# Adding the ninth map's product to the output with an accumulating DMA from the GpSimd queue, with the fold and final semaphores merged

A Trainium2 kernel in raw Bass, reviewed for correctness before it was run.

## The reference

~~~python
import numpy as np
import jax
import jax.numpy as jnp
def _softmax(x, axis=-1):
    return jax.nn.softmax(x, axis=axis)
def _gelu(x):
    return jax.nn.gelu(x, approximate=True)
def _silu(x):
    return jax.nn.silu(x)
def _sigmoid(x):
    return jax.nn.sigmoid(x)
def _layernorm(x, axis=-1, eps=1e-5):
    m = jnp.mean(x, axis=axis, keepdims=True)
    v = jnp.var(x, axis=axis, keepdims=True)
    return (x - m) / jnp.sqrt(v + eps)
def _scatter_add(tgt, idx, src, axis=0):
    return tgt.at[idx].add(src)
def _segment_sum(src, seg, n):
    return jax.ops.segment_sum(src, seg, n)
kernel_name = 'mk_conv_preact_d1_conv_nchw256_efd0a5'
def setup_inputs(seed: int = 0):
    np.random.seed(seed)
    _w = jnp.asarray
    def _rec_inputs():
        import jax
        import jax.numpy as jnp
        _gk = jax.random.key(seed)
        x = -0.0003957 + 1 * jax.random.normal(jax.random.fold_in(_gk, 1), (16, 256, 56, 56), jnp.float32)
        return x
    x = _rec_inputs()
    def _L0_conv_setup():
        import jax, jax.numpy as jnp
        import numpy as np
        OFFSETS8 = ((0, 1), (0, -1), (1, 0), (-1, 0), (1, 1), (1, -1), (-1, 1), (-1, -1))
        DIRS = 8
        key = jax.random.key(seed)
        k1, k2, k3, k4 = jax.random.split(key, 4)
        B, C, H, W = (16, 256, 56, 56)
        x = jax.random.normal(k1, (B, C, H, W), dtype=jnp.float32)
        dw_weight = jax.random.normal(k2, (C, 1, 3, 3), dtype=jnp.float32) * 0.1
        pw_weight = jax.random.normal(k3, (DIRS * C, C), dtype=jnp.float32) * 0.05
        pw_bias = jax.random.normal(k4, (DIRS * C,), dtype=jnp.float32) * 0.01
        return {'x': x, 'dw_weight': dw_weight, 'pw_weight': pw_weight, 'pw_bias': pw_bias}
    _L0_conv_all = _L0_conv_setup()
    _L0_conv_in = {k: v for k, v in _L0_conv_all.items() if k in ('dw_weight', 'pw_weight', 'pw_bias', )}
    del _L0_conv_all
    return {
        "x": x,
        "L0_conv_dw_weight": _L0_conv_in["dw_weight"],
        "L0_conv_pw_weight": _L0_conv_in["pw_weight"],
        "L0_conv_pw_bias": _L0_conv_in["pw_bias"],
    }
def reference(x, L0_conv_dw_weight, L0_conv_pw_weight, L0_conv_pw_bias):
    import jax
    import jax.numpy as jnp
    def _L0_conv_ref(x, dw_weight, pw_weight, pw_bias):
        import jax, jax.numpy as jnp
        import numpy as np
        OFFSETS8 = ((0, 1), (0, -1), (1, 0), (-1, 0), (1, 1), (1, -1), (-1, 1), (-1, -1))
        DIRS = 8
        B, C, H, W = x.shape
        h = jax.lax.conv_general_dilated(x, dw_weight, window_strides=(1, 1), padding=((1, 1), (1, 1)), dimension_numbers=('NCHW', 'OIHW', 'NCHW'), feature_group_count=C)
        h = jax.nn.gelu(h, approximate=False)
        maps = jnp.einsum('bchw,oc->bohw', h, pw_weight) + pw_bias[None, :, None, None]
        maps = maps.reshape(B, DIRS, C, H, W)
        out = jnp.zeros_like(x)
        for i, (dx, dy) in enumerate(OFFSETS8):
            diff = jnp.roll(x, shift=(dy, dx), axis=(-2, -1)) - x
            out = out + maps[:, i] * diff
        return out
    def _gn(v, G=32, eps=1e-5):
        B_, C_, H_, W_ = v.shape
        g = v.reshape(B_, G, C_ // G, H_, W_)
        m = jnp.mean(g, axis=(2, 3, 4), keepdims=True)
        s = jnp.var(g, axis=(2, 3, 4), keepdims=True)
        return ((g - m) / jnp.sqrt(s + eps)).reshape(v.shape)
    def _ln_c(v, eps=1e-6):
        m = jnp.mean(v, axis=1, keepdims=True)
        s = jnp.var(v, axis=1, keepdims=True)
        return (v - m) / jnp.sqrt(s + eps)
    def _ln_t(v, eps=1e-5):
        m = jnp.mean(v, axis=-1, keepdims=True)
        s = jnp.var(v, axis=-1, keepdims=True)
        return (v - m) / jnp.sqrt(s + eps)
    def _to_tokens(v):
        B_, C_, H_, W_ = v.shape
        return v.reshape(B_, C_, H_ * W_).transpose(0, 2, 1)
    def _from_tokens(t, like):
        B_, C_, H_, W_ = like.shape
        return t.transpose(0, 2, 1).reshape(B_, C_, H_, W_)
    x = x + _L0_conv_ref(_gn(x), L0_conv_dw_weight, L0_conv_pw_weight, L0_conv_pw_bias)
    return x
_drawn_inputs = setup_inputs
def setup_inputs(seed=0):
    import zlib
    import numpy as np
    out = dict(_drawn_inputs(seed))
    spreads = {}
    factors = {}
    for name, (base, spread) in spreads.items():
        noise = np.random.default_rng([zlib.crc32(name.encode()), seed]).standard_normal(out[name].shape)
        drawn = base * np.exp(spread * noise) if base else spread * noise
        out[name] = jnp.asarray(drawn.astype(out[name].dtype))
    for name, factor in factors.items():
        out[name] = (out[name] * factor).astype(out[name].dtype)
    return out
~~~

## The kernel before

This version passed the check below.

~~~python
import concourse.bass as bass
from concourse import mybir
from contextlib import ExitStack
def preact_directional_conv(nc, x, pw_t, pw_b, dw, out):
    F32, F32R = mybir.dt.float32, mybir.dt.float32r
    ALU, ACT, AX = mybir.AluOpType, mybir.ActivationFunctionType, mybir.AxisListType
    P = 128
    B, C, H, W = x.shape
    HALVES = C // P
    DIRS = 8
    ROWS = 8
    TILES = H // ROWS
    PX = ROWS * W
    HP, WP = H + 2, W + 2
    TR = ROWS + 2
    PLANE = HP * WP
    GROUP = 8
    EPS = 1e-5
    STEPS = 2 * TILES
    BODIES = B // 2
    BANK = 512
    SLICES = 2
    SROWS = H // SLICES
    PAIRS = ((0, 1, WP), (2, 3, 1), (4, 7, WP + 1), (6, 5, WP - 1))
    NP = len(PAIRS)
    MAPS = DIRS + 1
    UNITS = HALVES * NP + 1
    LAST = UNITS - 1
    ADDS = HALVES * (NP - 1)
    TAPS = 9
    CENTER = TAPS // 2
    TAPS_DVE = tuple(t for t in range(TAPS) if t != CENTER)
    NT = len(TAPS_DVE)
    UNITS_BODY = STEPS * UNITS
    MAP_GROUPS = 3
    CONV_BANK = 2 * MAP_GROUPS
    assert UNITS_BODY % MAP_GROUPS == 0
    GROUPS = [q % MAP_GROUPS for q in range(UNITS_BODY)]
    def last_user(q):
        p = q - 1
        while GROUPS[p % UNITS_BODY] != GROUPS[q]:
            p -= 1
        return p
    x_src = x.rearrange("b (g p) h w -> b g p h w", p=P)
    out_dst = out.rearrange("b (g p) h w -> b p g (h w)", p=P)
    ctx = ExitStack()
    with ctx:
        def sb(name, shape, dt=F32):
            return ctx.enter_context(nc.sbuf_tensor(name, shape, dt))
        def sem(name):
            return ctx.enter_context(nc.semaphore(name))
        def window(base, dims):
            return bass.AP(base.tensor, base.offset, [list(base.ap[0])] + [list(d) for d in dims])
        xpad_t = [sb(f"xpad{i}", [P, HALVES * PLANE]) for i in range(2)]
        xpad = [t[:].rearrange("p (g r c) -> p g r c", g=HALVES, c=WP) for t in xpad_t]
        xn = [sb(f"xn{i}", [P, HALVES, TR, WP]) for i in range(2)]
        hid = [sb(f"hid{i}", [P, HALVES, PX]) for i in range(2)]
        hhi = [sb(f"hhi{i}", [P, HALVES, PX], F32R) for i in range(2)]
        hlo = [sb(f"hlo{i}", [P, HALVES, PX], F32R) for i in range(2)]
        acc = [sb(f"acc{i}", [P, HALVES, 2, PX]) for i in range(2)]
        products = sb("products", [P, ADDS + 1, 2, PX])
        assert (ADDS + 1) * 2 * PX >= HALVES * H * W
        first = products[:].rearrange("p a s x -> p (a s x)")[:, 0:HALVES * H * W]
        first = first.rearrange("p (g c r w) -> p g c r w", g=HALVES, c=SLICES, w=W)
        outb = [sb(f"outb{i}", [P, HALVES, PX]) for i in range(2)]
        w_raw = xpad_t[1][:, 0:HALVES * MAPS * C].rearrange("p (k m) -> p k m", k=HALVES)
        w_dirs, w_ninth = slice(0, DIRS * C), slice(DIRS * C, MAPS * C)
        w_hi = sb("w_hi", [P, HALVES, MAPS * C], F32R)
        w_lo = sb("w_lo", [P, HALVES, MAPS * C], F32R)
        dw_f = sb("dw_f", [P, HALVES, 9])
        pb_f = sb("pb_f", [P, HALVES, MAPS])
        zeros = sb("zeros", [P, HALVES, 1, WP])
        neg_half = sb("neg_half", [P, HALVES])
        ones = sb("ones", [P, HALVES])
        squares_out = sb("squares_out", [P, SROWS, W])
        part_sums = sb("part_sums", [P, HALVES, SLICES])
        part_neg = sb("part_neg", [P, HALVES, SLICES])
        part_sq = sb("part_sq", [P, HALVES, SLICES])
        neg_mean_c = sb("neg_mean_c", [P, HALVES])
        moments = sb("moments", [P, 32])
        mom_t = sb("mom_t", [P, 32])
        sums = sb("sums", [P, 4])
        mean_t = sb("mean_t", [P, 32])
        dev_t = sb("dev_t", [P, 32])
        devs_t = sb("devs_t", [P, 32])
        mean_b = sb("mean_b", [P, 32])
        devs_b = sb("devs_b", [P, 32])
        var_eps = sb("var_eps", [P, HALVES])
        neg_mean = sb("neg_mean", [P, HALVES])
        rstd = [sb(f"rstd{i}", [P, HALVES]) for i in range(2)]
        shift = [sb(f"shift{i}", [P, HALVES]) for i in range(2)]
        bias = [sb(f"bias{i}", [P, HALVES, MAPS]) for i in range(2)]
        psum = ctx.enter_context(nc.psum_tensor("psum", [P, 8, BANK], F32))
        def rows_of(par, g, c):
            return xpad[par][:, g, 1 + c * SROWS:1 + (c + 1) * SROWS, 1:W + 1]
        conv = psum[:, CONV_BANK:CONV_BANK + HALVES, 0:PX]
        def maps(q):
            b = 2 * GROUPS[q % UNITS_BODY]
            return psum[:, b:b + 2, 0:PX]
        def unit_map(u, side):
            if u == LAST:
                return DIRS, side
            return PAIRS[u % NP][side], u // NP
        weights_in = sem("weights_in")
        small_in = sem("small_in")
        first_in = [[sem(f"first_in{g}{c}") for c in range(SLICES)] for g in range(HALVES)]
        x_in = [[sem(f"x_in{i}{g}") for g in range(HALVES)] for i in range(2)]
        out_sent = [sem(f"out_sent{i}") for i in range(2)]
        consts = sem("consts")
        pb_sum = sem("pb_sum")
        w_hi_s = sem("w_hi_s")
        w_lo_s = sem("w_lo_s")
        ninth_s = sem("ninth_s")
        first_s = sem("first_s")
        measure = sem("measure")
        stat = sem("stat")
        scales = sem("scales")
        wraps = sem("wraps")
        xn_s = sem("xn_s")
        start_s = sem("start_s")
        tap_s = sem("tap_s")
        gelu_s = sem("gelu_s")
        hhi_s = sem("hhi_s")
        hlo_s = sem("hlo_s")
        maps_s = sem("maps_s")
        biased_s = sem("biased_s")
        prod_s = sem("prod_s")
        added_s = sem("added_s")
        fold_s = sem("fold_s")
        final_s = sem("final_s")
        PROD0, ADD0, FOLD0, FINAL0, SENT0 = UNITS, ADDS, 2, 2, 16
        MEASURES = 2 * HALVES * SLICES + HALVES
        STAT = 14
        SCALES = 4
        CONSTS = 6
        NINTH = DIRS + 2
        HALF_STEPS = 2 * SLICES + 1
        GELU_AT, HHI_AT, NORM_AT, WRAP_AT = 1, 2, (3, 4), 7
        TAPS_FROM = 1
        SPLIT_H_AT, SCALES_AT = 3, 4
        STATS_AT = 4
        block = ctx.enter_context(nc.Block())
        def loop(engine, body):
            with engine.Fori(0, BODIES - 1) as i:
                body(i * STEPS, i * 2, False)
            body((BODIES - 1) * STEPS, (BODIES - 1) * 2, True)
        @block.sync
        def _(sp):
            def load_image(b, par):
                for g in range(HALVES):
                    sp.dma_start(xpad[par][:, g, 1:H + 1, 1:W + 1], x_src[b, g]).then_inc(x_in[par][g], 16)
            for g in range(HALVES):
                for c in range(SLICES):
                    sp.dma_start(first[:, g, c], x_src[0, g, :, c * SROWS:(c + 1) * SROWS, :]).then_inc(
                        first_in[g][c], 16)
            for par in range(2):
                sp.sem_inc(out_sent[par], SENT0)
            sp.dma_start(dw_f[:], dw.rearrange("(g p) t -> p g t", p=P)).then_inc(small_in, 16)
            sp.dma_start(pb_f[:, :, 0:DIRS], pw_b).then_inc(small_in, 16)
            sp.dma_start(w_raw[:, :, 0:DIRS * C], pw_t.rearrange("(k p) m -> p k m", p=P)).then_inc(weights_in, 16)
            sp.wait_ge(w_lo_s, 1)
            sp.wait_ge(ninth_s, NINTH)
            def body(n0, b0, last):
                for nl in range(STEPS):
                    t, par = nl % TILES, (nl // TILES) % 2
                    if t == 0 and not (last and nl):
                        sp.wait_ge(final_s, n0 + (nl + FINAL0))
                        load_image(b0 + par + 1, 1 - par)
                    sp.wait_ge(final_s, n0 + (nl + 1 + FINAL0))
                    sp.dma_start(out_dst[b0 + par, :, :, t * PX:(t + 1) * PX],
                                 outb[nl % 2][:]).then_inc(out_sent[nl % 2], 16)
            loop(sp, body)
            for par in range(2):
                sp.wait_ge(out_sent[par], 16 * B * TILES // 2 + SENT0)
        @block.gpsimd
        def _(pool):
            nc.gpsimd.memset(neg_half[:], -0.5).then_inc(consts, 1)
            nc.gpsimd.memset(ones[:], 1.0).then_inc(consts, 1)
            nc.gpsimd.memset(zeros[:], 0.0).then_inc(consts, 1)
            nc.gpsimd.memset(moments[:], 0.0).then_inc(consts, 1)
            for par in range(2):
                nc.gpsimd.memset(xn[par][:], 0.0).then_inc(consts, 1)
            pool.sem_inc(final_s, FINAL0)
            pool.sem_inc(fold_s, FOLD0)
            pool.sem_inc(added_s, ADD0)
            for c in range(SLICES):
                pool.wait_ge(first_in[0][c], 16)
                nc.gpsimd.tensor_copy(rows_of(0, 0, c), first[:, 0, c]).then_inc(x_in[0][0], 16 // SLICES)
            def norm_scales(j, par):
                pool.wait_ge(stat, j * STAT + STAT)
                nc.gpsimd.tensor_tensor(rstd[par][:], var_eps[:], neg_half[:], ALU.pow).then_inc(scales, 1)
                pool.wait_ge(scales, j * SCALES + 1)
                nc.gpsimd.tensor_tensor(shift[par][:], neg_mean[:], rstd[par][:], ALU.mult).then_inc(scales, 1)
                nc.gpsimd.tensor_tensor(bias[par][:], pb_f[:], window(rstd[par][:], [[1, HALVES], [0, MAPS]]),
                                        ALU.mult).then_inc(scales, 1)
                pool.wait_ge(scales, j * SCALES + 3)
                nc.gpsimd.tensor_tensor(bias[par][:, :, DIRS], bias[par][:, :, DIRS], ones[:],
                                        ALU.add).then_inc(scales, 1)
            def split_h(n, nl):
                par = nl % 2
                pool.wait_ge(hhi_s, n + 1)
                nc.gpsimd.tensor_tensor(hlo[par][:], hid[par][:], hhi[par][:].bitcast(F32),
                                        ALU.subtract).then_inc(hlo_s, 1)
            def add_pair(n0, nl, g, k):
                pool.wait_ge(prod_s, n0 * UNITS + (nl * UNITS + g * NP + k + 1 + PROD0))
                i = g * (NP - 1) + k - 1
                if k > 1:
                    pool.wait_ge(added_s, n0 * ADDS + (nl * ADDS + i + ADD0))
                a = acc[nl % 2][:, g]
                nc.gpsimd.tensor_tensor(a, a, products[:, i], ALU.add).then_inc(added_s, 1)
            def finish(n0, nl):
                n, a, o = n0 + nl, acc[nl % 2], outb[nl % 2]
                pool.wait_ge(added_s, n0 * ADDS + ((nl + 1) * ADDS + ADD0))
                pool.wait_ge(out_sent[nl % 2], n0 * 8 + (16 * (nl // 2) + SENT0))
                nc.gpsimd.tensor_tensor(o[:], a[:, :, 0, :], a[:, :, 1, :], ALU.add).then_inc(fold_s, 1)
                pool.wait_ge(fold_s, n + (1 + FOLD0))
                pool.wait_ge(prod_s, n0 * UNITS + ((nl + 1) * UNITS + PROD0))
                nc.gpsimd.tensor_tensor(o[:], o[:], products[:, ADDS], ALU.add).then_inc(final_s, 1)
            pool.wait_ge(consts, CONSTS)
            pool.wait_ge(pb_sum, 1)
            norm_scales(0, 0)
            pool.wait_ge(w_hi_s, 1)
            nc.gpsimd.tensor_tensor(w_lo[:, :, w_dirs], w_raw[:, :, w_dirs], w_hi[:, :, w_dirs].bitcast(F32),
                                    ALU.subtract).then_inc(w_lo_s, 1)
            w9 = w_raw[:, :, w_ninth]
            for d in range(1, DIRS):
                if d == DIRS // 2:
                    split_h(0, 0)
                pool.wait_ge(ninth_s, d)
                nc.gpsimd.tensor_tensor(w9, w9, w_raw[:, :, d * C:(d + 1) * C], ALU.subtract).then_inc(ninth_s, 1)
            pool.wait_ge(ninth_s, DIRS)
            nc.gpsimd.tensor_copy(w_hi[:, :, w_ninth], w9).then_inc(ninth_s, 1)
            pool.wait_ge(ninth_s, DIRS + 1)
            nc.gpsimd.tensor_tensor(w_lo[:, :, w_ninth], w9, w_hi[:, :, w_ninth].bitcast(F32),
                                    ALU.subtract).then_inc(ninth_s, 1)
            def body(n0, b0, last):
                for nl in range(STEPS):
                    t, par = nl % TILES, nl // TILES
                    for i in range(ADDS):
                        if i == SPLIT_H_AT and not (last and nl + 1 >= STEPS):
                            split_h(n0 + (nl + 1), nl + 1)
                        add_pair(n0, nl, i // (NP - 1), i % (NP - 1) + 1)
                        if i == SCALES_AT and t == 3 and not (last and par):
                            norm_scales(b0 + par + 1, 1 - par)
                    finish(n0, nl)
            loop(pool, body)
        @block.scalar
        def _(act):
            def wrap(b, par):
                for g in range(HALVES):
                    act.wait_ge(x_in[par][g], (b - par) * 8 + 16)
                v = xpad[par]
                nc.scalar.copy(v[:, :, 1:H + 1, 0:1], v[:, :, 1:H + 1, W:W + 1]).then_inc(wraps, 1)
                nc.scalar.copy(v[:, :, 1:H + 1, W + 1:WP], v[:, :, 1:H + 1, 1:2]).then_inc(wraps, 1)
                act.wait_ge(wraps, b * 4 + 2)
                nc.scalar.copy(v[:, :, 0:1, :], v[:, :, H:H + 1, :]).then_inc(wraps, 1)
                nc.scalar.copy(v[:, :, H + 1:HP, :], v[:, :, 1:2, :]).then_inc(wraps, 1)
            def slice_sum(rows, g, c):
                nc.scalar.activation(squares_out[:], rows, ACT.Copy,
                                     accum_out=part_sums[:, g, c:c + 1]).then_inc(measure, 1)
            def minus_mean(g):
                nc.scalar.activation(part_neg[:, g, :], part_sums[:, g, :], ACT.Copy, scale=-1.0 / (H * W),
                                     accum_out=neg_mean_c[:, g:g + 1]).then_inc(measure, 1)
            def slice_squares(rows, g, c):
                nc.scalar.activation(squares_out[:], rows, ACT.Square, bias=neg_mean_c[:, g:g + 1],
                                     accum_out=part_sq[:, g, c:c + 1]).then_inc(measure, 1)
            def measure_step(b, par, i):
                g, j = divmod(i, HALF_STEPS)
                if j == 0:
                    act.wait_ge(x_in[par][g], (b - par) * 8 + 16)
                if i:
                    act.wait_ge(measure, b * MEASURES + i)
                else:
                    act.wait_ge(stat, b * STAT)
                if j < SLICES:
                    slice_sum(rows_of(par, g, j), g, j)
                elif j == SLICES:
                    minus_mean(g)
                else:
                    slice_squares(rows_of(par, g, j - SLICES - 1), g, j - SLICES - 1)
            def measure_first():
                for i in range(HALF_STEPS):
                    if i < SLICES:
                        act.wait_ge(first_in[0][i], 16)
                    if i:
                        act.wait_ge(measure, i)
                    if i < SLICES:
                        slice_sum(first[:, 0, i], 0, i)
                    elif i == SLICES:
                        minus_mean(0)
                    else:
                        slice_squares(first[:, 0, i - SLICES - 1], 0, i - SLICES - 1)
                for c in range(SLICES):
                    act.wait_ge(first_in[1][c], 16)
                    nc.scalar.copy(rows_of(0, 1, c), first[:, 1, c]).then_inc(x_in[0][1], 16 // SLICES)
                act.wait_ge(first_s, SLICES + 2)
                act.wait_ge(measure, HALF_STEPS)
                slice_squares(first[:, 1, SLICES - 1], 1, SLICES - 1)
                act.sem_inc(measure, MEASURES - HALF_STEPS - 1)
            def normalise(nl, b, g):
                t, par, ip = nl % TILES, nl % 2, (nl // TILES) % 2
                r0, r1 = (1 if t == 0 else 0), (TR - 1 if t == TILES - 1 else TR)
                if g == 0 and t == 0:
                    nc.scalar.copy(xn[par][:, :, 0:1, :], zeros[:]).then_inc(xn_s, 1)
                    act.wait_ge(scales, b * SCALES + SCALES)
                if g == 0 and t == TILES - 1:
                    nc.scalar.copy(xn[par][:, :, TR - 1:TR, :], zeros[:]).then_inc(xn_s, 1)
                nc.scalar.activation(
                    xn[par][:, g, r0:r1, 1:W + 1], xpad[ip][:, g, t * ROWS + r0:t * ROWS + r1, 1:W + 1],
                    ACT.Identity, bias=shift[ip][:, g:g + 1], scale=rstd[ip][:, g:g + 1]).then_inc(xn_s, 1)
            def start_conv(n, nl, b, g):
                t, par = nl % TILES, nl % 2
                act.wait_ge(xn_s, b * (2 * TILES + 2) + (2 * t + g + 2 + (t == TILES - 1)))
                if nl >= 1 or not isinstance(n, int):
                    act.wait_ge(gelu_s, n)
                nc.scalar.activation(conv[:, g, :].rearrange("p (r c) -> p r c", c=W),
                                     xn[par][:, g, 1:1 + ROWS, 1:1 + W], ACT.Copy,
                                     scale=dw_f[:, g, CENTER:CENTER + 1]).then_inc(start_s, 1)
            def gelu(n, nl):
                act.wait_ge(tap_s, n * (2 * NT) + 2 * NT)
                nc.scalar.activation(hid[nl % 2][:], conv, ACT.Gelu).then_inc(gelu_s, 1)
            def split_h_hi(n, nl):
                act.wait_ge(gelu_s, n + 1)
                nc.scalar.copy(hhi[nl % 2][:], hid[nl % 2][:]).then_inc(hhi_s, 1)
            def add_bias(n0, nl, u):
                ip, q = (nl // TILES) % 2, nl * UNITS + u
                for side in range(2):
                    d, g = unit_map(u, side)
                    act.wait_ge(maps_s, n0 * (2 * UNITS) + (2 * q + side + 1))
                    m = maps(q)[:, side, :]
                    nc.scalar.activation(m, m, ACT.Identity, bias=bias[ip][:, g, d:d + 1],
                                         scale=rstd[ip][:, g:g + 1]).then_inc(biased_s, 1)
            MEASURE_AT = ((1, 0), (1, 3), (1, 6), (1, 8), (2, 1), (2, 4), (2, 7), (3, 0), (3, 2), (3, 4))
            assert len(MEASURE_AT) == MEASURES
            measure_first()
            wrap(0, 0)
            act.wait_ge(weights_in, 16)
            nc.scalar.activation(w_raw[:, :, w_ninth], w_raw[:, :, 0:C], ACT.Copy, scale=-1.0).then_inc(ninth_s, 1)
            act.wait_ge(consts, CONSTS)
            act.wait_ge(small_in, 32)
            for g in range(HALVES):
                normalise(0, 0, g)
                start_conv(0, 0, 0, g)
            for g in range(HALVES):
                normalise(1, 0, g)
            gelu(0, 0)
            for g in range(HALVES):
                start_conv(1, 1, 0, g)
            split_h_hi(0, 0)
            for g in range(HALVES):
                normalise(2, 0, g)
            def body(n0, b0, last):
                for nl in range(STEPS):
                    t, par, n = nl % TILES, nl // TILES, n0 + nl
                    more = lambda k: not (last and nl + k >= STEPS)
                    b2, b3 = b0 + (nl + 2) // TILES, b0 + (nl + 3) // TILES
                    for u in range(UNITS):
                        add_bias(n0, nl, u)
                        if (t, u) in MEASURE_AT and not (last and par):
                            measure_step(b0 + par + 1, 1 - par, MEASURE_AT.index((t, u)))
                        if u == GELU_AT and more(1):
                            gelu(n + 1, nl + 1)
                        if u == GELU_AT and more(2):
                            for g in range(HALVES):
                                start_conv(n + 2, nl + 2, b2, g)
                        if u == HHI_AT and more(1):
                            split_h_hi(n + 1, nl + 1)
                        for g in range(HALVES):
                            if u == NORM_AT[g] and more(3):
                                normalise(nl + 3, b3, g)
                        if u == WRAP_AT and t == 2 and not (last and par):
                            wrap(b0 + par + 1, 1 - par)
            loop(act, body)
        @block.vector
        def _(dve):
            def group_stats(b):
                done = [0]
                def then(ins):
                    ins.then_inc(stat, 1)
                    done[0] += 1
                def wait():
                    dve.wait_ge(stat, b * STAT + done[0])
                by8 = lambda v: v.rearrange("p (a e) -> p a e", e=GROUP)
                wide = lambda v: window(v, [[1, 32 // GROUP], [0, GROUP]])
                dve.wait_ge(measure, b * MEASURES + MEASURES)
                then(nc.vector.reduce_sum(sums[:, 0:HALVES], part_sq[:], axis=AX.X))
                then(nc.vector.tensor_scalar(moments[:, 0:3:2], neg_mean_c[:], -1.0, None, ALU.mult))
                wait()
                then(nc.vector.tensor_scalar(moments[:, 1:4:2], sums[:, 0:HALVES], 1.0 / (H * W), None, ALU.mult))
                wait()
                then(nc.vector.transpose(mom_t[:], moments[:]))
                wait()
                then(nc.vector.reduce_sum(sums[:], by8(mom_t[:]), axis=AX.X))
                wait()
                then(nc.vector.tensor_scalar(by8(mean_t[:]), wide(sums[:]), 1.0 / GROUP, None, ALU.mult))
                wait()
                then(nc.vector.tensor_tensor(dev_t[:], mom_t[:], mean_t[:], ALU.subtract))
                wait()
                then(nc.vector.tensor_tensor(dev_t[:], dev_t[:], dev_t[:], ALU.mult))
                wait()
                then(nc.vector.reduce_sum(sums[:], by8(dev_t[:]), axis=AX.X))
                wait()
                then(nc.vector.tensor_scalar(by8(devs_t[:]), wide(sums[:]), 1.0 / GROUP, None, ALU.mult))
                wait()
                then(nc.vector.transpose(mean_b[:], mean_t[:]))
                then(nc.vector.transpose(devs_b[:], devs_t[:]))
                wait()
                then(nc.vector.scalar_tensor_tensor(var_eps[:], mean_b[:, 1:4:2], EPS, devs_b[:, 0:3:2],
                                                    ALU.add, ALU.add))
                then(nc.vector.tensor_scalar(neg_mean[:], mean_b[:, 0:3:2], -1.0, None, ALU.mult))
            def multiply(n0, b, nl, u):
                t, ip, q = nl % TILES, (nl // TILES) % 2, nl * UNITS + u
                g, k = divmod(u, NP)
                if t == 0 and u == 0:
                    dve.wait_ge(wraps, b * 4 + 4)
                if u == 0:
                    dve.wait_ge(fold_s, n0 + (nl - 1 + FOLD0))
                if u == LAST:
                    dve.wait_ge(final_s, n0 + (nl + FINAL0))
                    to = products[:, ADDS]
                elif k == 0:
                    to = acc[nl % 2][:, g]
                else:
                    i = g * (NP - 1) + k - 1
                    dve.wait_ge(added_s, n0 * ADDS + (nl * ADDS + (i + 1 - ADDS) + ADD0))
                    to = products[:, i]
                at = (t * ROWS + 1) * WP + 1
                if u == LAST:
                    step = PLANE
                else:
                    at += g * PLANE - PAIRS[k][2]
                    step = 2 * PAIRS[k][2]
                dve.wait_ge(biased_s, n0 * (2 * UNITS) + (2 * q + 2))
                nc.vector.tensor_tensor(to.rearrange("p s (r c) -> p s r c", c=W),
                                        maps(q).rearrange("p s (r c) -> p s r c", c=W),
                                        window(xpad_t[ip][:, at:at + 1], [[step, 2], [WP, ROWS], [1, W]]),
                                        ALU.mult).then_inc(prod_s, 1)
            def tap(n, nl, g, j):
                ky, kx = divmod(TAPS_DVE[j], 3)
                if j == 0:
                    dve.wait_ge(start_s, n * 2 + (g + 1))
                else:
                    dve.wait_ge(tap_s, n * (2 * NT) + (2 * (j - 1) + g + 1))
                d = conv[:, g, :].rearrange("p (r c) -> p r c", c=W)
                nc.vector.scalar_tensor_tensor(
                    d, xn[nl % 2][:, g, ky:ky + ROWS, kx:kx + W], dw_f[:, g, TAPS_DVE[j]:TAPS_DVE[j] + 1],
                    d, ALU.mult, ALU.add).then_inc(tap_s, 1)
            def measure_first():
                centered = acc[0][:].rearrange("p g s x -> p (g s x)")[:, 0:SROWS * W]
                for c in range(SLICES):
                    dve.wait_ge(first_in[1][c], 16)
                    nc.vector.reduce_sum(part_sums[:, 1, c:c + 1], first[:, 1, c].rearrange("p r w -> p (r w)"),
                                         axis=AX.X).then_inc(first_s, 1)
                dve.wait_ge(first_s, SLICES)
                nc.vector.reduce_sum(sums[:, 0:1], part_sums[:, 1, :], axis=AX.X).then_inc(first_s, 1)
                dve.wait_ge(first_s, SLICES + 1)
                nc.vector.tensor_scalar(neg_mean_c[:, 1:2], sums[:, 0:1], -1.0 / (H * W), None,
                                        ALU.mult).then_inc(first_s, 1)
                for c in range(SLICES - 1):
                    dve.wait_ge(first_s, SLICES + 2 + 2 * c)
                    nc.vector.tensor_scalar(centered, first[:, 1, c].rearrange("p r w -> p (r w)"),
                                            neg_mean_c[:, 1:2], None, ALU.add).then_inc(first_s, 1)
                    dve.wait_ge(first_s, SLICES + 3 + 2 * c)
                    nc.vector.scalar_tensor_tensor(centered, centered, 1.0, centered, ALU.mult, ALU.mult,
                                                   accum_out=part_sq[:, 1, c:c + 1]).then_inc(first_s, 1)
            measure_first()
            dve.wait_ge(small_in, 32)
            nc.vector.reduce_sum(pb_f[:, :, DIRS], pb_f[:, :, 0:DIRS], axis=AX.X, negate=True).then_inc(pb_sum, 1)
            dve.wait_ge(first_s, SLICES + 2 + 2 * (SLICES - 1))
            dve.wait_ge(consts, CONSTS)
            group_stats(0)
            dve.wait_ge(weights_in, 16)
            nc.vector.tensor_copy(w_hi[:, :, w_dirs], w_raw[:, :, w_dirs]).then_inc(w_hi_s, 1)
            dve.sem_inc(prod_s, PROD0)
            for n in range(2):
                for j in range(NT):
                    for g in range(HALVES):
                        tap(n, n, g, j)
            def body(n0, b0, last):
                for nl in range(STEPS):
                    t, par, n = nl % TILES, nl // TILES, n0 + nl
                    for u in range(UNITS):
                        multiply(n0, b0 + par, nl, u)
                        if u >= TAPS_FROM and not (last and nl + 2 >= STEPS):
                            for g in range(HALVES):
                                tap(n + 2, nl + 2, g, u - TAPS_FROM)
                        if (t, u) == (3, STATS_AT) and not (last and par):
                            group_stats(b0 + par + 1)
            loop(dve, body)
        @block.tensor
        def _(pe):
            def make_maps(n0, nl, u):
                n, par, q = n0 + nl, nl % 2, nl * UNITS + u
                pe.wait_ge(prod_s, n0 * UNITS + (last_user(q) + 1 + PROD0))
                if u == 0:
                    pe.wait_ge(hhi_s, n + 1)
                if u == LAST:
                    pe.wait_ge(ninth_s, NINTH)
                for side in range(2):
                    d, g = unit_map(u, side)
                    col = d * C + g * P
                    steps = [(w, hhi, kk) for kk in range(HALVES) for w in (w_hi, w_lo)]
                    steps += [(w_hi, hlo, kk) for kk in range(HALVES)]
                    for s, (w, h, kk) in enumerate(steps):
                        if u == 0 and side == 0 and s == 2 * HALVES:
                            pe.wait_ge(hlo_s, n + 1)
                        last = nc.tensor.matmul(maps(q)[:, side, :], w[:, kk, col:col + P], h[par][:, kk, :],
                                                start=s == 0, stop=s == len(steps) - 1)
                    last.then_inc(maps_s, 1)
            pe.wait_ge(w_lo_s, 1)
            def body(n0, b0, last):
                for nl in range(STEPS):
                    for u in range(UNITS):
                        make_maps(n0, nl, u)
            loop(pe, body)
def kernel(x, L0_conv_dw_weight, L0_conv_pw_weight, L0_conv_pw_bias):
    import numpy as np
    import concourse.bacc as bacc
    from concourse.bass_utils import run_bass_kernel_spmd
    x = np.ascontiguousarray(x)
    arrays = {
        "x": x,
        "pw_t": np.ascontiguousarray(np.asarray(L0_conv_pw_weight).T),
        "pw_b": np.ascontiguousarray(np.asarray(L0_conv_pw_bias).reshape(8, -1, 128).transpose(2, 1, 0)),
        "dw": np.ascontiguousarray(L0_conv_dw_weight).reshape(x.shape[1], 9),
    }
    nc = bacc.Bacc("TRN2", target_bir_lowering=False, num_devices=1)
    args = {k: nc.dram_tensor(k, a.shape, mybir.dt.from_np(a.dtype), kind="ExternalInput").ap()
            for k, a in arrays.items()}
    out = nc.dram_tensor("out", x.shape, mybir.dt.float32, kind="ExternalOutput").ap()
    preact_directional_conv(nc, out=out, **args)
    r = run_bass_kernel_spmd(nc, [arrays], core_ids=[0])
    return r.results[0]["out"]
~~~

## The change

The change takes one elementwise add per step off GpSimd. The folded accumulator is stored to `out` as soon as it is ready, and the ninth product is then added in DRAM by a GpSimd DMA with `accum_op=ALU.add`. `products` gains a second ninth slot so that one can be sent while the next is computed, with `ninth_sent[i]` guarding reuse. `fold_s` is dropped because the fold is now the last operation on `outb` and can signal `final_s` itself.

~~~diff
--- before.py
+++ after.py
@@ -57,9 +57,9 @@
         hid = [sb(f"hid{i}", [P, HALVES, PX]) for i in range(2)]
         hhi = [sb(f"hhi{i}", [P, HALVES, PX], F32R) for i in range(2)]
         hlo = [sb(f"hlo{i}", [P, HALVES, PX], F32R) for i in range(2)]
         acc = [sb(f"acc{i}", [P, HALVES, 2, PX]) for i in range(2)]
-        products = sb("products", [P, ADDS + 1, 2, PX])
+        products = sb("products", [P, ADDS + 2, 2, PX])
         assert (ADDS + 1) * 2 * PX >= HALVES * H * W
         first = products[:].rearrange("p a s x -> p (a s x)")[:, 0:HALVES * H * W]
         first = first.rearrange("p (g c r w) -> p g c r w", g=HALVES, c=SLICES, w=W)
         outb = [sb(f"outb{i}", [P, HALVES, PX]) for i in range(2)]
@@ -125,11 +125,11 @@
         maps_s = sem("maps_s")
         biased_s = sem("biased_s")
         prod_s = sem("prod_s")
         added_s = sem("added_s")
-        fold_s = sem("fold_s")
         final_s = sem("final_s")
-        PROD0, ADD0, FOLD0, FINAL0, SENT0 = UNITS, ADDS, 2, 2, 16
+        ninth_sent = [sem(f"ninth_sent{i}") for i in range(2)]
+        PROD0, ADD0, FINAL0, SENT0 = UNITS, ADDS, 2, 16
         MEASURES = 2 * HALVES * SLICES + HALVES
         STAT = 14
         SCALES = 4
         CONSTS = 6
@@ -171,8 +171,9 @@
                                  outb[nl % 2][:]).then_inc(out_sent[nl % 2], 16)
             loop(sp, body)
             for par in range(2):
                 sp.wait_ge(out_sent[par], 16 * B * TILES // 2 + SENT0)
+                sp.wait_ge(ninth_sent[par], 16 * B * TILES // 2)
         @block.gpsimd
         def _(pool):
             nc.gpsimd.memset(neg_half[:], -0.5).then_inc(consts, 1)
             nc.gpsimd.memset(ones[:], 1.0).then_inc(consts, 1)
@@ -180,9 +181,8 @@
             nc.gpsimd.memset(moments[:], 0.0).then_inc(consts, 1)
             for par in range(2):
                 nc.gpsimd.memset(xn[par][:], 0.0).then_inc(consts, 1)
             pool.sem_inc(final_s, FINAL0)
-            pool.sem_inc(fold_s, FOLD0)
             pool.sem_inc(added_s, ADD0)
             for c in range(SLICES):
                 pool.wait_ge(first_in[0][c], 16)
                 nc.gpsimd.tensor_copy(rows_of(0, 0, c), first[:, 0, c]).then_inc(x_in[0][0], 16 // SLICES)
@@ -211,12 +211,15 @@
             def finish(n0, nl):
                 n, a, o = n0 + nl, acc[nl % 2], outb[nl % 2]
                 pool.wait_ge(added_s, n0 * ADDS + ((nl + 1) * ADDS + ADD0))
                 pool.wait_ge(out_sent[nl % 2], n0 * 8 + (16 * (nl // 2) + SENT0))
-                nc.gpsimd.tensor_tensor(o[:], a[:, :, 0, :], a[:, :, 1, :], ALU.add).then_inc(fold_s, 1)
-                pool.wait_ge(fold_s, n + (1 + FOLD0))
+                nc.gpsimd.tensor_tensor(o[:], a[:, :, 0, :], a[:, :, 1, :], ALU.add).then_inc(final_s, 1)
+            def add_ninth(n0, b0, nl):
+                i, t, par = nl % 2, nl % TILES, (nl // TILES) % 2
+                pool.wait_ge(out_sent[i], n0 * 8 + (16 * (nl // 2 + 1) + SENT0))
                 pool.wait_ge(prod_s, n0 * UNITS + ((nl + 1) * UNITS + PROD0))
-                nc.gpsimd.tensor_tensor(o[:], o[:], products[:, ADDS], ALU.add).then_inc(final_s, 1)
+                pool.dma_start(out_dst[b0 + par, :, :, t * PX:(t + 1) * PX], products[:, ADDS + i],
+                               accum_op=ALU.add).then_inc(ninth_sent[i], 16)
             pool.wait_ge(consts, CONSTS)
             pool.wait_ge(pb_sum, 1)
             norm_scales(0, 0)
             pool.wait_ge(w_hi_s, 1)
@@ -241,9 +244,12 @@
                             split_h(n0 + (nl + 1), nl + 1)
                         add_pair(n0, nl, i // (NP - 1), i % (NP - 1) + 1)
                         if i == SCALES_AT and t == 3 and not (last and par):
                             norm_scales(b0 + par + 1, 1 - par)
+                        if i == ADDS - 2 and nl:
+                            add_ninth(n0, b0, nl - 1)
                     finish(n0, nl)
+                add_ninth(n0, b0, STEPS - 1)
             loop(pool, body)
         @block.scalar
         def _(act):
             def wrap(b, par):
@@ -413,12 +419,13 @@
                 g, k = divmod(u, NP)
                 if t == 0 and u == 0:
                     dve.wait_ge(wraps, b * 4 + 4)
                 if u == 0:
-                    dve.wait_ge(fold_s, n0 + (nl - 1 + FOLD0))
+                    dve.wait_ge(final_s, n0 + (nl - 1 + FINAL0))
                 if u == LAST:
-                    dve.wait_ge(final_s, n0 + (nl + FINAL0))
-                    to = products[:, ADDS]
+                    if nl >= 2 or not isinstance(n0, int):
+                        dve.wait_ge(ninth_sent[nl % 2], n0 * 8 + 16 * (nl // 2))
+                    to = products[:, ADDS + nl % 2]
                 elif k == 0:
                     to = acc[nl % 2][:, g]
                 else:
                     i = g * (NP - 1) + k - 1
~~~

## The check

The check is the build for the chip, then a run in the instruction-level simulator with its race detector on. The run must end, and the outputs must be finite and agree with the reference within bounds. The ways it can end:

A. it passes
B. a data race: two accesses to the same memory (SBUF, PSUM or DRAM) that nothing orders, a PSUM bank conflict among them
C. a semaphore race: a wait that different increments can meet, or an increment or clear that is not ordered with a wait and can change what the wait sees
D. deadlock or hang: instructions wait on each other for ever, whether the build finds the cycle, the simulator stops, or the run times out
E. NaN or inf turns up in an output or on the way
F. wrong values: finite, but they differ from the reference by more than the check allows
G. a read of memory that was never written or still holds another tile's data, or an access out of bounds
H. the build refuses the kernel: no space, an operand or instruction that the hardware rules do not allow, or a check of the builder such as low-precision accumulation
I. the chip stops the program with an error

## The review, before the run

The constants are UNITS = 9, LAST = 8, ADDS = 6, STEPS = 14, BODIES = 8, PROD0 = 9 and FINAL0 = 2, which gives 112 steps.

**What `final_s` now means (least trusted).** Before, the instruction that raised `final_s` stood behind `pool.wait_ge(prod_s, n0 * UNITS + ((nl + 1) * UNITS + PROD0))`. A count of n + 2 therefore said that every multiply of step n-1 was done, the ninth included. That wait has moved into `add_ninth`, and `finish` now waits only for `added_s` and `out_sent`.

SP still takes `final_s` as permission to overwrite an image: `sp.wait_ge(final_s, n0 + (nl + FINAL0))`, then `load_image(b0 + par + 1, 1 - par)`. In trip 0 at nl = 7, SP waits for 9, which `finish(6)` supplies.
- `finish(6)` needs `added_s` >= 48.
- The last of those adds (g = 1, k = 3) waits for `prod_s` >= 54 + 8 + 9 = 71.
- The LAST multiply of step 6 is the increment to 72, and nothing on this path waits for it.
- That multiply reads `xpad_t[0]` from `(6 * 8 + 1) * WP + 1`, which is rows 49 to 56 of both halves. `load_image(2, 0)` writes rows 1 to 56 of the same buffer.

SP has no other wait that covers this read. The GpSimd instructions before `finish(6)` reach only `add_ninth(5)`, which waits for step 5's products. The read and the DMA write are unordered, and this recurs at each later image change that loads. In time the read probably starts first, but no semaphore says so.

**Reuse of the ninth slots.** DVE writes `products[:, ADDS + nl % 2]` while the DMA of step n-2 may still be reading it. The guard is `if nl >= 2 or not isinstance(n0, int)`. Inside `Fori`, `n0` is symbolic and the wait is emitted.

The peeled last body has `n0` = 98, a plain int, so nl = 0 and nl = 1 skip the wait. Step 98 should wait for `ninth_sent[0]` >= 784 and step 99 for `ninth_sent[1]` >= 784. The remaining waits on `final_s` show at most that GpSimd issued the earlier DMA, not that it landed. This is a second unordered pair: a DMA source read against a DVE write.

**Closed points.**
- DRAM order: `add_ninth` waits `out_sent[i]` >= n0*8 + 16*(nl//2 + 1) + 16, which is the full count of that step's store. The accumulate cannot pass the plain write, and tiles are disjoint.
- `outb` reuse: `finish` still waits for the store of step n-2.
- `acc` reuse: DVE at u = 0 waits `final_s` >= n + 1, so the fold of step n-2 is done. This equals the old `fold_s` wait.
- `ninth_sent` arithmetic: 56 DMAs per parity times 16 is 896, which matches SP's final wait. The per-trip offset is 14*8 = 112 = 7*16.
- Sharing of `ninth_sent`: where the guard is emitted, only one DMA per semaphore is in flight. In the last body the next wait (800 at step 100) needs every DMA issued so far, so no wait is ambiguous.
- Deadlock: `add_ninth(nl-1)` needs the store of step nl-1 and LAST of nl-1. LAST needs only the DMA of nl-3, which was issued a step earlier. The end-of-body call also closes.
- `first` overlays slots 0 to 6 exactly (6272 elements). DVE's first writes still follow `wraps` and `measure`, and slot 7 lies outside it.
- Space: the extra slot adds 3584 bytes per partition, for about 180 KB in all. The Trainium skill's SBUF page gives about 208 KiB usable on trn2.
- DMA legality: the Trainium skill's DMA page ties accumulation to the GpSimd queue, which is the one used. Shapes are [128, 2, 448] fp32 on both sides, with no cast.
- Numerics: the same fp32 sum in the same order, with the last add done by the DMA.

The simulator's detector should meet the `xpad` pair first, at the second image of trip 0, long before the last body.

A 0.05, B 0.87, C 0.02, D 0.01, E 0.01, F 0.01, G 0.01, H 0.02, I 0.00
Forecast: B

## The result

The version failed with a data race.

~~~text
RaceCondition: Single-core race (core 0)
WRITE(xpad0) without proper synchronization with prior op READ(xpad0) which is DVE instruction #241, but this WRITE is only synchronized with DVE instructions through #238. The current op is SDMA packets on HWDGE queue of SP (qSPDynamicHW) engines 0,1,2,3,4,5,6,7,8,9,10,11,12,13,14,15 (#16 on engine 0).
Prior Instruction I-4728 : DVE TensorTensor wait:S[biased_s]>=R[DVE_tmp_4725] out=[dt.float32@products_set+5376:[[7168, 128], [1, 896]]] in=[dt.float32@psum_set+2048:[[4096, 128], [512, 2], [1, 448]], dt.float32@xpad0_set+2843:[[6728, 128], [3364, 2], [58, 8], [1, 56]]] op=AluOpType.mult  update:S[prod_s]++1
Current Instruction I-150 :  SP DMACopy out=[dt.float32@xpad0_set+59:[[6728, 128], [58, 56], [1, 56]], R64[SP_bcreg0_lo:SP_bcreg0_hi]] in=[dt.float32@x_set:R[SP_tmp_148][[896, 448], [1, 1], [1, 896]], R64[SP_bcreg0_lo:SP_bcreg0_hi]] queue=qSPDynamicHW mode=Copy oob_is_err=True cce_op=AluOpType.bypass single_packet=False ant_dge_precooked=False  update:S[x_in00]+=16
~~~

## The repair

A later version passed the same check. Against the failing version:

~~~diff
--- before.py
+++ after.py
@@ -72,6 +72,7 @@
         zeros = sb("zeros", [P, HALVES, 1, WP])
         neg_half = sb("neg_half", [P, HALVES])
         ones = sb("ones", [P, HALVES])
+        spare = [sb(f"spare{i}", [P, 1]) for i in range(2)]
         squares_out = sb("squares_out", [P, SROWS, W])
         part_sums = sb("part_sums", [P, HALVES, SLICES])
         part_neg = sb("part_neg", [P, HALVES, SLICES])
@@ -164,7 +165,7 @@
                 for nl in range(STEPS):
                     t, par = nl % TILES, (nl // TILES) % 2
                     if t == 0 and not (last and nl):
-                        sp.wait_ge(final_s, n0 + (nl + FINAL0))
+                        sp.wait_ge(prod_s, n0 * UNITS + (nl * UNITS + PROD0))
                         load_image(b0 + par + 1, 1 - par)
                     sp.wait_ge(final_s, n0 + (nl + 1 + FINAL0))
                     sp.dma_start(out_dst[b0 + par, :, :, t * PX:(t + 1) * PX],
@@ -172,7 +173,7 @@
             loop(sp, body)
             for par in range(2):
                 sp.wait_ge(out_sent[par], 16 * B * TILES // 2 + SENT0)
-                sp.wait_ge(ninth_sent[par], 16 * B * TILES // 2)
+                sp.wait_ge(ninth_sent[par], 16 * B * TILES // 2 + SENT0)
         @block.gpsimd
         def _(pool):
             nc.gpsimd.memset(neg_half[:], -0.5).then_inc(consts, 1)
@@ -181,8 +182,11 @@
             nc.gpsimd.memset(moments[:], 0.0).then_inc(consts, 1)
             for par in range(2):
                 nc.gpsimd.memset(xn[par][:], 0.0).then_inc(consts, 1)
+            pool.wait_ge(consts, CONSTS)
             pool.sem_inc(final_s, FINAL0)
             pool.sem_inc(added_s, ADD0)
+            for i in range(2):
+                pool.dma_start(spare[i][:], zeros[:, 0, 0, 0:1]).then_inc(ninth_sent[i], SENT0)
             for c in range(SLICES):
                 pool.wait_ge(first_in[0][c], 16)
                 nc.gpsimd.tensor_copy(rows_of(0, 0, c), first[:, 0, c]).then_inc(x_in[0][0], 16 // SLICES)
@@ -422,8 +426,7 @@
                 if u == 0:
                     dve.wait_ge(final_s, n0 + (nl - 1 + FINAL0))
                 if u == LAST:
-                    if nl >= 2 or not isinstance(n0, int):
-                        dve.wait_ge(ninth_sent[nl % 2], n0 * 8 + 16 * (nl // 2))
+                    dve.wait_ge(ninth_sent[nl % 2], n0 * 8 + (16 * (nl // 2) + SENT0))
                     to = products[:, ADDS + nl % 2]
                 elif k == 0:
                     to = acc[nl % 2][:, g]
~~~

## Which parts matter

Each of these was run through the same check:

- the repair without its part at lines 175 to 175 (from `sp.wait_ge(ninth_sent[par], 16 * B * TILES // 2)`) of the failing version: passed the check
- only the part of the repair at lines 167 to 167 (from `sp.wait_ge(final_s, n0 + (nl + FINAL0))`) of the failing version: failed with a data race ("RaceCondition: Single-core race (core 0) / WRITE(products) without proper synchronization with prior op READ(products) that updates ninth_sent0 to 784, but this WRITE only waited on ninth_sent0 >= 768. The prior op is SDMA packets on SWDGE queue 0 (qPoolDynamic) engines 0,1,2,3,4,5,6,7,8,9,10,11,12,13,14,15 (#96 on engine 0). / Prior Instruction I-1097 :  PL DMACopy out=[dt.float32@out_set:R[Pool_tmp_1095][[3136, 128], [401408, 2], [1, 448]], R64[Pool_bcreg1_lo:Pool_bcreg1_hi]] in=[dt.float32@products_set+5376:[[7168, 128], [448, 2], [1, 448]], R64[Pool_")
- only the part of the repair at lines 425 to 426 (from `if nl >= 2 or not isinstance(n0, int):`) of the failing version: deadlocked ("DeadlockException: Deadlock detected! / simulate(): machine quiescent with 31 timeline(s) still parked — deadlock: /   core 0 I-10136: parked on SemWait { wait: SyncWait { sync_type: semaphore, id: 132, ant_name: Some("final_s"), wait_mode: sem_ge_reg, wait_value: None, wait_reg: Some("SP_tmp_95") }, receive_overhead_ns: 0 }")
- the repair without its part at lines 184 to 186 (from `pool.sem_inc(final_s, FINAL0)`) of the failing version: deadlocked ("DeadlockException: Deadlock detected! / simulate(): machine quiescent with 31 timeline(s) still parked — deadlock: /   core 0 I-10140: parked on SemWait { wait: SyncWait { sync_type: semaphore, id: 132, ant_name: Some("final_s"), wait_mode: sem_ge_reg, wait_value: None, wait_reg: Some("SP_tmp_97") }, receive_overhead_ns: 0 }")
- the repair without its part at lines 425 to 426 (from `if nl >= 2 or not isinstance(n0, int):`) of the failing version: failed with a semaphore race ("SemaphoreRace: DVE (I-4172) waits for semaphore $133 ninth_sent0 >= 16, which can be met by Pool (I-260) (incremented it to 16) and also by Pool (I-402) (incremented it to 32): on hardware the wait may pass after either.")
- only the part of the repair at lines 75 to 75 (from `squares_out = sb("squares_out", [P, SROWS, W])`) of the failing version: failed with a data race, as before

## Why

The fault is a meaning lost when `fold_s` and `final_s` were merged. Before the change, `final_s` rose on the ninth-map add, which stood behind `pool.wait_ge(prod_s, n0 * UNITS + ((nl + 1) * UNITS + PROD0))`. It therefore also said that DVE had finished the step's LAST multiply. After the change the fold raises `final_s`, and that `prod_s` wait lives in `add_ninth`, which runs in the next step or, for the last step of a body, after `finish` at the body's end. SP still used the old signal as leave to overwrite an image: `sp.wait_ge(final_s, n0 + (nl + FINAL0))`.

The message fits step 6. `products_set+5376` is 6 * 896, slot ADDS + 0, so nl is even. `xpad0_set+2843` is 49 * 58 + 1, so t = 6. The write at `xpad0_set+59` is row 1, column 1 of half 0. In SP's code only nl = 7 loads parity 0.

At nl = 7 in trip 0 SP waits for 9. `finish(6)` gives it, and its last add waits for `prod_s` >= 71, the u = 7 multiply. DVE issues 54 instructions before its loop, 25 for each of steps 0 to 5, and 14 in `group_stats` at (3, 4), which makes 218. In step 6 the u = 7 multiply is then #238, two taps follow, and LAST is #241. These are the tool's two numbers, so the count fits trip 0.

A second fault waited behind it. `if nl >= 2 or not isinstance(n0, int):` drops the wait in the first two steps of the peeled last body, where n0 is the int 98. With only line 167 repaired, the tool reports a write to `products` that had waited for 768 although the prior read raises `ninth_sent0` to 784. Step 96 waited for 84 * 8 + 16 * 6 = 768. Its DMA, the 49th on that semaphore, brings 784, and step 98 should have waited for it.

**What the repair does**
- Line 167 cures the first race. SP now waits for `prod_s` >= 72 at nl = 7, which is LAST itself. The run with this part alone no longer reports `xpad0`.
- Lines 425 to 426 cure the second by waiting always, with `SENT0` added.
- Lines 184 to 186 supply that initial count with two small DMAs, after a `consts` wait that covers `zeros`. The primer and the raised threshold need each other.
 - Raised wait without the primer: DVE's LAST of step 0 is its first instruction with this wait, and it waits for `ninth_sent[0]` >= 16. `add_ninth(0)` comes later in GpSimd's order, in step 1 after adds that need DVE's step 1 multiplies. DVE waits for a DMA that GpSimd cannot issue until DVE goes on. SP, parked on `final_s`, is downstream. Removing lines 184 to 186 from the full repair also deadlocks.
 - Primer without the new wait: the old threshold 16 can be met by the primer or by the next DMA, which the tool reports as a semaphore race.
- Line 75 only provides the primer's destination. Alone it changes nothing.
- Line 175 has nothing to do with either race, since the repair passes without it. It corrects the final count from 896 to 912, so that SP's own wait covers the last DMAs.

A smaller repair may be line 167 together with deleting the `if` and keeping the old thresholds, with no primer (not run). The evidence does not settle whether the checker would accept it.

## On a chip

Harm is possible on a chip, not certain: if LAST ran late, the image DMA could replace rows it still reads and the ninth product would be silently wrong. The Trainium skill's architecture page calls unsynchronised concurrent access to the same memory a real hazard, and the code has no semaphore between the two, but no chip run is shown and the usual timing margin is not known.

## The review in hindsight

The review was right in letter, buffer and instruction. The deciding step was asking what `final_s` still proved once the `prod_s` wait had moved: "The LAST multiply of step 6 is the increment to 72, and nothing on this path waits for it." It then found that multiply's reader rows and the overwriting `load_image(2, 0)`, and checked that SP had no other cover. The tool's message shows this pair exactly.

Its second pair was also confirmed. It said that the peeled body skips the wait for 784 at step 98, and the run with only line 167 repaired failed on `ninth_sent0` at 784 against 768. Its prediction of which pair comes first held too. No real flaw shows against the runs.

## What to carry to other kernels

When two semaphores are merged, or an increment moves to an earlier instruction, list every waiter on the surviving semaphore and check which reads its count still covers. A write that reuses a buffer must be ordered after every earlier reader of it. When a loop has a peeled last trip, evaluate guards such as `isinstance(n0, int)` with that trip's numbers, because they may drop a wait exactly where earlier DMAs are still in flight. Starting credit for a semaphore and the thresholds of its waits must change together: at DVE's wait, one without the other gave a deadlock or a semaphore race here, while SP's stale final count passed the check.
